# A change to a kernel

A Trainium2 kernel in raw Bass. Each change is traced through the code before it is run; then its result is given, and at the end why.

## The inputs

From the reference program:

~~~python
kernel_name = 'mk_xattn_ffn_d1_seqx_r2_6e580a'
~~~

The reference program's inputs, by name, type and shape:

~~~text
x: float32 [4, 2048, 512]
ctx_1024: float32 [4, 154, 512]
L0_xattn_Wq: float32 [512, 512]
L0_xattn_bq: float32 [512]
L0_xattn_Wk: float32 [512, 512]
L0_xattn_bk: float32 [512]
L0_xattn_Wv: float32 [512, 512]
L0_xattn_bv: float32 [512]
L0_xattn_Wo: float32 [512, 512]
L0_xattn_bo: float32 [512]
L0_ffn_w1: float32 [2048, 512]
L0_ffn_conv_w: float32 [2048, 1, 3]
L0_ffn_conv_b: float32 [2048]
L0_ffn_w2: float32 [512, 2048]
~~~

## The kernel

This version passes the check below. Parts that the changes do not touch are left out, as marked.

~~~python
from contextlib import ExitStack
import concourse.bass as bass
from concourse import mybir
ALU = mybir.AluOpType
ACT = mybir.ActivationFunctionType
AX = mybir.AxisListType
F32 = mybir.dt.float32
F16 = mybir.dt.float16
F8 = mybir.dt.float8e4
P = 128
HALF = 1536.0
ROUND = 1.5 * 2.0 ** 23
WS = 256.0
# ... lines 14 to 16 left out
def build(nc, x, ctx_in, Wq, bq, Wk, bk, Wv, bv, Wo, bo, w1, conv_w, conv_b, w2, out):
    NBATCH, L, D = x.shape
    S = ctx_in.shape[1]
    CH = w1.shape[0]
    HD = 32
    NG = D // P
    J = P // HD
    H = NG * J
    KT = D // P
    CT = CH // P
    TB = 512
    TT = TB // P
    BPB = L // TB
# ... lines 30 to 33 left out
    PAIR = 2 * S
    CG = CT // 4
    NS = NG * (J + 1)
# ... lines 37 to 42 left out
    def at(t, per, k):
        return t * per + k
    with ExitStack() as ctx:
        def sb(name, shape, dt):
            return ctx.enter_context(nc.sbuf_tensor(name, shape, dt))
        def sem(name):
            return ctx.enter_context(nc.semaphore(name))
        identf = sb("identf", [P, P], F32)
        identh = sb("identh", [P, P], F16)
        onesf = sb("onesf", [P, P], F32)
        zmain = sb("zmain", [P, NG, HD], F32)
        ztail = sb("ztail", [P, NG, P], F32)
        sel = sb("sel", [P, NG, P], F32)
        maskq = sb("maskq", [P, 2, 2, S], F16)
        maskk = sb("maskk", [P, S], F16)
        maskt = sb("maskt", [P, S], F16)
        negh = sb("negh", [P, P], F16)
        onesh = sb("onesh", [P, TB], F16)
        mhalf = sb("mhalf", [P, TT], F32)
        WqT = sb("WqT", [P, 2, KT, D], F16)
        WoT = sb("WoT", [P, 2, KT, D], F16)
        w1T = sb("w1T", [P, KT, CH], F8)
        w2T = sb("w2T", [P, CT, D], F8)
        brow = sb("brow", [2, 2, D], F16)
        bias1 = sb("bias1", [P, CT], F32)
        csum2 = sb("csum2", [1, D], F16)
# ... lines 69 to 71 left out
        kB = sb("kB", [P, NG, J * S], F16)
# ... lines 73 to 75 left out
        xr = sb("xr", [P, 4, TT, D], F32)
        xn = sb("xn", [P, TT, D], F32)
        hl = sb("hl", [P, 2, KT, TB], F16)
        qhl = sb("qhl", [P, 2, NG, TB], F16)
        qs = sb("qs", [P, H, TB], F16)
        pexp = sb("pexp", [P, 3, TB], F32)
        osb = sb("osb", [P, NG, TB], F32)
        rz = sb("rz", [P, TB], F32)
# ... lines 84 to 90 left out
        pm = sb("pm", [P, 2, TB], F32)
        r2 = sb("r2", [P, TB], F32)
        dgs = sb("dgs", [P, TT, P], F32)
        dgr = pm[:, 0, :].rearrange("p (i n) -> p i n", i=TT)
# ... lines 95 to 103 left out
        s2 = sb("s2", [P, TT], F32)
        negm = sb("negm", [P, TT, H], F16)
        negmT = sb("negmT", [H, TB], F16)
        ps = ctx.enter_context(nc.psum_tensor("ps", [P, 8, 512], F32))
        A = [ps[:, i, :] for i in range(6)]
        F = [ps[:, 6 + i, :] for i in range(2)]
        def halves(bank, n):
            return bank.bitcast(F16)[:, 0:n]
        def hq(c):
            return h[:, c, :].bitcast(F16)[:, 0:2 * TB:2]
# ... lines 114 to 152 left out
        kb_in = sem("kb_in")
# ... lines 154 to 158 left out
        xt_ok = sem("xt_ok")
        xth = sem("xth")
        xtl = sem("xtl")
        q_ok = sem("q_ok")
        qh_ok = sem("qh_ok")
        ql_ok = sem("ql_ok")
        q_in = sem("q_in")
        sq_ok = sem("sq_ok")
        mx_ok = sem("mx_ok")
        mt_ok = sem("mt_ok")
        mtc = sem("mtc")
        m_in = sem("m_in")
        s_ok = sem("s_ok")
        e_ok = sem("e_ok")
        pv_ok = sem("pv_ok")
        o_ok = sem("o_ok")
        rz_ok = sem("rz_ok")
        rb_ok = sem("rb_ok")
        at_ok = sem("at_ok")
        ah_ok = sem("ah_ok")
        al_ok = sem("al_ok")
        op_ok = sem("op_ok")
        x2_ok = sem("x2_ok")
# ... lines 182 to 197 left out
        pm_ok = sem("pm_ok")
        pmt_ok = sem("pmt_ok")
        fm = sem("fm")
        r2_ok = sem("r2_ok")
        r2c = sem("r2c")
        u_ok = sem("u_ok")
        hq_ok = sem("hq_ok")
        y_ok = sem("y_ok")
        out_ok = sem("out_ok")
# ... lines 207 to 212 stand in the diff
            with eng.Fori(0, NBATCH - 1) as b:
                for j in range(BPB):
                    slot(b * BPB + (BPB - 1 + j), (BPB - 1 + j) % BPB, None, b)
            for s in range(NB - 1, NB + 2):
                slot(s, s % BPB, s // BPB)
        def stages(s):
            if isinstance(s, int):
# ... lines 220 to 222 left out
        def _(sp):
            for i, W in enumerate((Wk, Wv, Wq, Wo)):
                sp.dma_start(wnat[:, i], W.rearrange("(i p) k -> p i k", p=P)).then_inc(w_ld[i], 16)
                if i == 0:
                    sp.dma_start(ctxm, ctx_in[:, 0:P, :].rearrange("b p d -> p b d")).then_inc(ctx_ld, 16)
                    sp.dma_start(ctxt, ctx_in[:, P:S, :].rearrange("b p d -> p b d")).then_inc(ctx_ld, 16)
            for i, b in enumerate((bq, bo, bk, bv)):
                sp.dma_start(osb[0:1, i, :], b.rearrange("(a d) -> a d", a=1)).then_inc(brow_in, 16)
# ... lines 231 to 235 left out
            sp.dma_start(brow[1:2, :, :], low[:, 0:2]).then_inc(biaslo_in, 16)
# ... lines 237 to 267 left out
            def slot(s, m, b_static, b=None):
                do_q, do_a, do_f = stages(s)
# ... lines 270 to 316 left out
        def _(pool):
# ... lines 318 to 369 left out
            def slot(s, m, b_static, b=None):
                do_q, do_a, do_f = stages(s)
# ... lines 372 to 374 left out
                def scale(c):
# ... lines 376 to 389 left out
        def _(pe):
            mm, tp = nc.tensor.matmul, nc.tensor.transpose
            pe.wait_ge(const_ok, CONSTS)
            def split_products(bank, terms, start=True, stop=True):
                n = len(terms)
                for i, (a, b_) in enumerate(terms):
                    r = mm(bank, a, b_, start=start and i == 0, stop=stop and i == n - 1)
                return r
# ... lines 398 to 425 left out
            for k in range(NG):
                for half in range(2):
# ... lines 428 to 430 left out
                    terms = [(WkT[:, a, i, k * P:(k + 1) * P], ctxT[:, c, i, cols])
# ... lines 432 to 435 left out
            for b_ in range(NBATCH):
                for lo_, hi_ in ((0, P), (P, S)):
# ... lines 438 to 442 left out
                    terms = [(ctxT[:, c, i, cols], WvT[:, a, i, :])
# ... lines 444 to 453 left out
            def w_turn(w):
                pe.wait_ge(w_step, 9 * w + 8)
                for c in range(CT):
                    if w or c >= 2:
                        pe.wait_ge(w_out, w * CT + c - 1)
                    bank = halves(F[c % 2], 512)
# ... lines 460 to 472 left out
            def slot(s, m, b_static, b=None):
                do_q, do_a, do_f = stages(s)
# ... lines 475 to 478 left out
                def score(i):
                    gi, j = divmod(i, J + 1)
                    bank = A[i % 3]
# ... lines 482 to 504 left out
                def pv(i):
# ... lines 506 to 527 left out
                def carry(bank):
                    mm(bank[:, 0:2], negh[:], onesh[:, 0:2], start=True, stop=True)
                def mm1_halo():
                    if ffn_before:
                        pe.wait_ge(out_ok, at(s, 4, 4 - 12))
                    pe.wait_ge(edge, at(s, 5, 2 - 10))
                    carry(F[0])
                    for c in range(CT):
                        for k in range(KT):
                            r = mm(F[0][:, 2 * c:2 * c + 2], w1T[:, k, c * P:(c + 1) * P], xe[:, k, :],
                                   start=k == 0, stop=k == KT - 1)
                    r.then_inc(halo_ok, 1)
                def mm1(c):
                    if c == 1:
                        pe.wait_ge(edge, at(s, 5, 4 - 10))
                    elif c >= 2:
                        pe.wait_ge(g_ok, at(s, 2 * CT, 2 * (c - 1) - 4 * CT))
                    if c >= 1:
                        carry(F[(c + 1) % 2])
# ... lines 547 to 642 stand in the diff
                        for i in range(TT):
                            r = tp(bank[:, i * P:(i + 1) * P], hlq(i)[:, k * P:(k + 1) * P], identh[:])
                        r.then_inc(xqt_ok, 1)
                    pe.wait_ge(dgs_ok, at(s, 1, 1))
                    pe.wait_ge(xqc, at(s, KT, KT))
# ... lines 648 to 670 stand in the diff
            slot(0, 0, 0)
            pe.wait_ge(w_step, 9)
            w_sums(1)
            w_turn(1)
            pe.wait_ge(w_step, 18)
            slot(1, 1, 0)
            slot(2, 2, 0)
            with pe.Fori(0, NBATCH - 1) as b:
                for j in range(BPB):
                    slot(b * BPB + (BPB - 1 + j), (BPB - 1 + j) % BPB, None, b)
            for s in range(NB - 1, NB + 2):
                slot(s, s % BPB, s // BPB)
        @block.scalar
        def _(act):
            def copy(o, i, **kw):
                return nc.scalar.activation(o, i, ACT.Copy, **kw)
            n = 0
            for k in range(KT):
                for half in range(2):
                    act.wait_ge(su_tp, n + 1)
                    copy(ctxT[:, 0, k, half * PAIR:(half + 1) * PAIR], A[n % 2][:, 0:PAIR]).then_inc(su_hi, 1)
                    n += 1
            for WT in (WkT, WvT, WqT, WoT):
                for k in range(KT):
                    act.wait_ge(su_tp, n + 1)
                    copy(WT[:, 0, k, :], A[n % 2][:, :], scale=WS).then_inc(su_hi, 1)
# ... lines 697 to 706 left out
            for b_ in range(NBATCH):
                for part, rows in ((0, P), (1, S1)):
# ... lines 709 to 713 left out
                    copy(vsb[0:rows, 2 * part + b_ % 2, :], A[2 + n % 2][0:rows, :], scale=1.0 / WS).then_inc(su_kvh, 1)
                    n += 1
            act.wait_ge(small_in, 32)
            def slot(s, m, b_static, b=None):
                do_q, do_a, do_f = stages(s)
                def exp(i):
                    act.wait_ge(s_ok, at(s, NS, i + 1))
                    if i >= 3:
                        act.wait_ge(pv_ok, at(s, NS, i - 2))
                    nc.scalar.activation(pexp[:, i % 3, :], A[i % 3], ACT.Exp).then_inc(e_ok, 1)
                def o_copy(k):
                    act.wait_ge(pv_ok, at(s, NS, (J + 1) * (k + 1)))
                    if k == 0 and not (isinstance(s, int) and s == 0):
                        act.wait_ge(xqt_ok, at(s, KT, 0))
                    if k == 0 and isinstance(s, int) and s == 0:
                        for q in v_out:
                            act.wait_ge(q, 64)
                    copy(osb[:, k, :], A[3 + 2 * (k % 2)]).then_inc(o_ok, 1)
                def tap0(c):
                    act.wait_ge(g_ok, at(s, 2 * CT, 2 * (c + 1) - 4 * CT))
                    if c == 0:
                        if isinstance(s, int) and s == 2:
                            act.wait_ge(w_tp, 2 * CT)
                        else:
                            act.wait_ge(y_ok, at(s, TT, -2 * TT))
                    nc.scalar.activation(h[:, c, :], g[:, c % 3, 0:TB], ACT.Identity, bias=cb[:, c:c + 1],
                                         scale=cw[:, c, 0:1]).then_inc(c0_ok, 1)
# ... lines 741 to 765 stand in the diff
                        act.wait_ge(u_ok, at(s, CT, -2 * CT))
                    copy(r2[:], F[0]).then_inc(r2c, 1)
# ... lines 768 to 813 stand in the diff
            ve = nc.vector
            dve.wait_ge(const_ok, CONSTS)
            dve.wait_ge(brow_in, 64)
            bl = pm[0:1, :, :].rearrange("p a t -> p (a t)").bitcast(F16).rearrange("p (a t) -> p a t", a=4)
            ve.tensor_scalar(osb[0:1, :, :], osb[0:1, :, :], WS, None, ALU.mult).then_inc(bias_ok, 1)
            dve.wait_ge(bias_ok, 1)
            for a, row in ((0, brow), (2, kvrow)):
                r = ve.tensor_copy(row[0:1, :, :], osb[0:1, a:a + 2, :])
            r.then_inc(bias_ok, 1)
            dve.wait_ge(bias_ok, 2)
            for a, row in ((0, brow), (2, kvrow)):
                r = ve.tensor_tensor(bl[:, a:a + 2], osb[0:1, a:a + 2, :], row[0:1, :, :], ALU.subtract)
            r.then_inc(bias_ok, 1)
            n = 0
            for k in range(KT):
                for half in range(2):
                    dve.wait_ge(su_hi, n + 1)
                    o = slice(half * PAIR, (half + 1) * PAIR)
                    ve.tensor_tensor(ctxT[:, 1, k, o], A[n % 2][:, 0:PAIR], ctxT[:, 0, k, o], ALU.subtract).then_inc(su_lo, 1)
                    n += 1
            for WT in (WkT, WvT, WqT, WoT):
                for k in range(KT):
                    dve.wait_ge(su_hi, n + 1)
                    ve.scalar_tensor_tensor(out=WT[:, 1, k, :], in0=A[n % 2][:, :], scalar=WS, in1=WT[:, 0, k, :],
                                            op0=ALU.mult, op1=ALU.subtract).then_inc(su_lo, 1)
# ... lines 839 to 891 left out
            def slot(s, m, b_static, b=None):
                do_q, do_a, do_f = stages(s)
                mf = m % 2
                mt = (m + 2) % BPB
                def norm1_stats():
                    dve.wait_ge(x_in, at(s, 16, 32))
                    for i in range(TT):
                        r = ve.bn_stats(st1[:, i, :], xr[:, (m + 1) % 4, i, :])
                    r.then_inc(ln1, 1)
                    dve.wait_ge(ln1, at(s, 6, 7))
                    ve.memset(tick[:], 0.0)
                    for i in range(TT):
                        r = ve.bn_aggr(mv1[:, i, :], st1[:, i, :])
                    r.then_inc(ln1, 1)
                    dve.wait_ge(ln1, at(s, 6, 8))
                    ve.tensor_scalar(nw1[:, 0, :], mv1[:, :, 1], EPS, None, ALU.add).then_inc(ln1, 1)
                def norm1():
                    dve.wait_ge(pw1, at(s, 1, 2))
                    rsqrt(ln1, s, 6, 9, nw1)
                    if do_a:
                        dve.wait_ge(xt_ok, at(s, KT, KT))
                    else:
                        for q in k_out:
                            dve.wait_ge(q, 64)
                    for i in range(TT):
                        ve.tensor_scalar(xn[:, i, :], xr[:, (m + 1) % 4, i, :], mv1[:, i, 0:1], nw1[:, 2, i:i + 1],
                                         ALU.subtract, ALU.mult).then_inc(xn_ok, 1)
                def edges():
                    last = mt == BPB - 1
                    r_ = (m + 1) % 2
                    if last:
                        ve.memset(se[:, 1:2], 0.0).then_inc(edge, 1)
                        ve.memset(xe[:, :, 1:2], 0.0).then_inc(edge, 1)
                    else:
                        dve.wait_ge(src, at(s, 1, 0))
                        ve.tensor_copy(se[:, 1:2], srow[:, r_, 0:1]).then_inc(edge, 1)
                        ve.tensor_copy(xe[:, :, 1:2], xqT[:, r_, :, 0:1]).then_inc(edge, 1)
                def halo():
                    dve.wait_ge(halo_ok, at(s, 1, -1))
                    ve.tensor_tensor(gh[:], F[0][:, 0:2 * CT].rearrange("p (c e) -> p c e", e=2),
                                     bias1[:].unsqueeze(2).to_broadcast([P, CT, 2]), ALU.add).then_inc(edge, 1)
                    dve.wait_ge(edge, at(s, 5, 3 - 10))
                    ve.tensor_tensor(gh[:], gh[:], se[:].unsqueeze(1).to_broadcast([P, CT, 2]), ALU.mult).then_inc(edge, 1)
                    dve.wait_ge(edge, at(s, 5, 4 - 10))
                    if mt == BPB - 1:
                        ve.tensor_copy(xe[:, :, 0:1], xqT[:, mf, :, TB - 1:TB])
                        ve.memset(se[:, 0:1], 0.0).then_inc(edge, 1)
                    else:
                        ve.tensor_copy(xe[:, :, 0:1], xqT[:, mf, :, TB - 1:TB])
                        ve.tensor_copy(se[:, 0:1], srow[:, mf, TB - 1:TB]).then_inc(edge, 1)
                def dequant(c):
                    dve.wait_ge(h1_ok, at(s, CT, c + 1 - 2 * CT))
                    if c >= 3:
                        dve.wait_ge(c2_ok, at(s, CT, c - 2 - 2 * CT))
                    ve.scalar_tensor_tensor(out=g[:, c % 3, 1:TB + 1], in0=F[(c + 1) % 2], scalar=bias1[:, c:c + 1],
                                            in1=srow[:, mf, :], op0=ALU.add, op1=ALU.mult).then_inc(g_ok, 1)
                    ve.tensor_copy(g[:, c % 3, 0:TB + 2:TB + 1], gh[:, c, :]).then_inc(g_ok, 1)
                def taps(c):
                    dve.wait_ge(c0_ok, at(s, CT, c + 1 - 2 * CT))
                    ve.scalar_tensor_tensor(out=h[:, c, :], in0=g[:, c % 3, 1:TB + 1], scalar=cw[:, c, 1:2],
                                            in1=h[:, c, :], op0=ALU.mult, op1=ALU.add).then_inc(c1_ok, 1)
                    dve.wait_ge(c1_ok, at(s, CT, c + 1 - 2 * CT))
                    ve.scalar_tensor_tensor(out=h[:, c, :], in0=g[:, c % 3, 2:TB + 2], scalar=cw[:, c, 2:3],
                                            in1=h[:, c, :], op0=ALU.mult, op1=ALU.add).then_inc(c2_ok, 1)
                def absmax(k):
                    dve.wait_ge(si_ok, at(s, CT, 8 * (k + 1) - 2 * CT))
                    if k == 0 and not (isinstance(s, int) and s == 2):
                        dve.wait_ge(r2_ok, at(s, 1, -2))
                    ve.tensor_reduce(pm[:, k, :], h[:, 8 * k:8 * k + 8, :].rearrange("p c t -> p t c"), AX.X, ALU.max,
                                     apply_absolute_value=True).then_inc(pm_ok, 1)
                def scales2():
                    dve.wait_ge(pmt_ok, at(s, 1, -1))
                    ve.tensor_reduce(qm2[:, 0, :], ps[:, 6:8, :].rearrange("p b (i n) -> p (b i) n", n=2 * P),
                                     AX.X, ALU.max).then_inc(fm, 1)
                    dve.wait_ge(fm, at(s, 6, 1 - 12))
                    ve.tensor_scalar(qm2[:, 1, :], qm2[:, 0, :], EPS, None, ALU.max).then_inc(fm, 1)
                    dve.wait_ge(fm, at(s, 6, 2 - 12))
                    ve.reciprocal(qm2[:, 2, :], qm2[:, 1, :]).then_inc(fm, 1)
                    ve.tensor_scalar(s2[:], qm2[:, 1, :], mw[:, 1, 3:4], None, ALU.mult).then_inc(fm, 1)
                    dve.wait_ge(fm, at(s, 6, 4 - 12))
                    ve.tensor_scalar(qm2[:, 3, :], qm2[:, 2, :], QMAX, None, ALU.mult).then_inc(fm, 1)
                    dve.wait_ge(fm, at(s, 6, 5 - 12))
# ... lines 974 to 1017 stand in the diff
                    r.then_inc(ln2, 1)
                    dve.wait_ge(ln2, at(s, 11, 1))
                    ve.memset(tick[:], 0.0)
                    for i in range(TT):
                        r = ve.bn_aggr(mv2[:, i, :], st2[:, i, :])
# ... lines 1023 to 1034 stand in the diff
                    for i in range(TT):
                        r = ve.tensor_scalar(osb[:, i, :], xr[:, m, i, :], mv2[:, i, 0:1], nw2[:, 2, i:i + 1],
                                             ALU.subtract, ALU.mult)
                    r.then_inc(ln2, 1)
                    dve.wait_ge(ln2, at(s, 11, 7))
                    ve.tensor_reduce(qm1[:, 0, :], osb[:], AX.X, ALU.max, apply_absolute_value=True).then_inc(ln2, 1)
                    dve.wait_ge(ln2, at(s, 11, 8))
                    ve.tensor_scalar(qm1[:, 1, :], qm1[:, 0, :], EPS, None, ALU.max).then_inc(ln2, 1)
                    dve.wait_ge(ln2, at(s, 11, 9))
                    ve.reciprocal(qm1[:, 2, :], qm1[:, 1, :])
                    ve.tensor_scalar(qm1[:, 0, :], qm1[:, 1, :], mw[:, 0, 3:4], None, ALU.mult).then_inc(ln2, 1)
                    dve.wait_ge(ln2, at(s, 11, 10))
                    ve.tensor_scalar(qm1[:, 3, :], qm1[:, 2, :], QMAX, None, ALU.mult).then_inc(ln2, 1)
                    dve.wait_ge(ln2, at(s, 11, 11))
                    for i in range(TT):
                        ve.tensor_scalar(hlq(i), osb[:, i, :], qm1[:, 3, i:i + 1], HALF, ALU.mult, ALU.add).then_inc(xq_ok, 1)
                    if not (isinstance(s, int) and s == 0):
                        dve.wait_ge(sr_ok, at(s, 1, 0))
# ... lines 1053 to 1074 stand in the diff
            ternary(1)
            slot(1, 1, 0)
            slot(2, 2, 0)
            with dve.Fori(0, NBATCH - 1) as b:
                for j in range(BPB):
                    slot(b * BPB + (BPB - 1 + j), (BPB - 1 + j) % BPB, None, b)
            for s in range(NB - 1, NB + 2):
                slot(s, s % BPB, s // BPB)
_INS = ["x", "ctx_1024", "L0_xattn_Wq", "L0_xattn_bq", "L0_xattn_Wk", "L0_xattn_bk", "L0_xattn_Wv", "L0_xattn_bv",
        "L0_xattn_Wo", "L0_xattn_bo", "L0_ffn_w1", "L0_ffn_conv_w", "L0_ffn_conv_b", "L0_ffn_w2"]
def kernel(**inputs):
# ... lines 1086 to 1090 left out
    for name in _INS:
        a = np.ascontiguousarray(inputs[name])
        arrays[f"in_{name}"] = a
        args.append(nc.dram_tensor(f"in_{name}", a.shape, mybir.dt.from_np(a.dtype), kind="ExternalInput").ap())
# ... lines 1095 to 1098 left out
~~~

## The check

Each version is built for the chip and then run in the instruction-level simulator with its race detector on. The run must end, and the outputs must be finite and agree with the reference within bounds. A version can fail by a data race, a semaphore race, a deadlock, NaN or inf, wrong values, a read of memory that it has not written, or a refusal by the build. The simulator fills memory that was never written with NaN and refuses most reads of bytes that still belong to an earlier tile. The race detector takes semaphore waits and drains, with what follows from them, as order. Queue order serves between TensorE's matmuls and transposes, except in the row-tile case below; on another engine it does not order a compute instruction's write after an earlier compute instruction's read, whatever the distance. It also counts as data races, when nothing orders them, two engines on one PSUM bank and 32-partition quadrant, reads included; two matmuls from different row tiles of one tiling mode into one bank and quadrant; and two Pool instructions in which different Q7 cores both read or both write the same 16 partitions, the cores being counted from each operand's start partition. A wait on an engine's compute instruction covers its earlier compute instructions. Most reads of SBUF or PSUM bytes last written under another tensor's name are refused, padding included.

## Change 1, to the kernel above

~~~diff
--- before.py
+++ after.py
@@ -207,6 +207,10 @@
         stored = sem("stored")
         CONSTS = 17 + 3 + 2 + J + NG * (2 + J) + 1
         block = ctx.enter_context(nc.Block())
+        LASTU = 11
+        def score_tiles(c):
+            n = LASTU + 1
+            return range(NS * c // n, NS * (c + 1) // n) if c < n else range(0)
         def slots(eng, slot):
             for s in range(-1, BPB - 1):
                 slot(s, s % BPB, s // BPB)
@@ -547,96 +551,83 @@
                     for k in range(KT):
                         r = mm(F[(c + 1) % 2], w1T[:, k, c * P:(c + 1) * P], xqT[:, m % 2, k, :], start=k == 0, stop=k == KT - 1)
                     r.then_inc(h1_ok, 1)
-                if do_f:
-                    mm1_halo()
-                for G in range(4):
-                    lag = 2
-                    for i in range(G * (J + 1), (G + 1) * (J + 1)):
-                        if do_a:
-                            score(i)
-                            if i >= lag:
-                                pv(i - lag)
-                        if do_f and i % (J + 1) < CG:
-                            mm1(G * CG + i % (J + 1))
-                if do_a:
-                    for i in range(NS - 2, NS):
-                        pv(i)
-                if do_a:
-                    pe.wait_ge(rz_ok, at(s, 1, 1))
-                    pe.wait_ge(o_ok, at(s, NG, NG))
-                    for k in range(NG):
-                        if k >= 2:
-                            pe.wait_ge(at_ok, at(s, NG, k - 1))
-                        mm(A[k % 2], sel[:, k, :], rz[:], start=True, stop=True).then_inc(rb_ok, 1)
-                if do_f:
-                    pe.wait_ge(pm_ok, at(s, 2, 2 - 4))
-                    for i in range(TT):
-                        for k in range(2):
-                            r = tp(F[i // 2][:, (2 * (i % 2) + k) * P:(2 * (i % 2) + k + 1) * P], pm[:, k, i * P:(i + 1) * P], identf[:])
-                    r.then_inc(pmt_ok, 1)
-                if do_f:
-                    pe.wait_ge(fm, at(s, 6, 6 - 12))
-                    for i in range(TT):
-                        r = mm(F[0][:, i * P:(i + 1) * P], onesf[:], dgr[:, i, :], start=True, stop=True)
-                    r.then_inc(r2_ok, 1)
-                if do_a:
-                    for i in range(TT):
-                        if i == 0:
-                            pe.wait_ge(ah_ok, at(s, NG, NG))
-                            pe.wait_ge(al_ok, at(s, NG, NG))
-                        if i >= 2:
-                            pe.wait_ge(x2_ok, at(s, TT, i - 1))
-                        terms = [(hl[:, c, k, i * P:(i + 1) * P], WoT[:, a, k, :])
-                                 for k in range(KT) for a, c in ((0, 0), (0, 1), (1, 0))]
-                        terms.append((onesh[0:2, 0:P], brow[:, 1, :]))
-                        split_products(A[4 + i % 2], terms).then_inc(op_ok, 1)
-                if do_q:
-                    for k in range(KT):
+                def turn_x(ks):
+                    for k in ks:
                         if k == 0:
                             pe.wait_ge(xn_ok, at(s, TT, 2 * TT))
-                        else:
-                            if k >= 2:
-                                pe.wait_ge(xtl, at(s, KT, KT + k - 1))
+                            if do_a:
+                                pe.wait_ge(e_ok, at(s, NS, NS))
+                        if k >= 2:
+                            pe.wait_ge(xtl, at(s, KT, KT + k - 1))
                         for i in range(TT):
-                            r = tp(A[2 + k % 2][:, i * P:(i + 1) * P], xn[:, i, k * P:(k + 1) * P], identf[:])
+                            r = tp(A[k % 2][:, i * P:(i + 1) * P], xn[:, i, k * P:(k + 1) * P], identf[:])
                         r.then_inc(xt_ok, 1)
+                def project_q(k):
+                    if k == 0:
+                        pe.wait_ge(xth, at(s, KT, 2 * KT))
+                        pe.wait_ge(xtl, at(s, KT, 2 * KT))
+                        if do_a:
+                            pe.wait_ge(o_ok, at(s, NG, NG))
+                    if k >= 2:
+                        pe.wait_ge(ql_ok, at(s, NG, NG + k - 1))
+                    terms = [(WqT[:, a, i, k * P:(k + 1) * P], hl[:, c, i, :])
+                             for i in range(KT) for a, c in ((0, 0), (0, 1), (1, 0))]
+                    terms.append((brow[:, 0, k * P:(k + 1) * P], onesh[0:2, :]))
+                    split_products(A[2 + k % 2], terms).then_inc(q_ok, 1)
+                def spread_sums(k):
+                    if k == 0:
+                        pe.wait_ge(rz_ok, at(s, 1, 1))
+                        pe.wait_ge(o_ok, at(s, NG, NG))
+                        if do_q:
+                            pe.wait_ge(xtl, at(s, KT, 2 * KT))
+                    if k >= 2:
+                        pe.wait_ge(at_ok, at(s, NG, k - 1))
+                    mm(A[k % 2], sel[:, k, :], rz[:], start=True, stop=True).then_inc(rb_ok, 1)
+                def project_out(i):
+                    if i == 0:
+                        pe.wait_ge(ah_ok, at(s, NG, NG))
+                        pe.wait_ge(al_ok, at(s, NG, NG))
+                    if i >= 2:
+                        pe.wait_ge(x2_ok, at(s, TT, i - 1))
+                    terms = [(hl[:, c, k, i * P:(i + 1) * P], WoT[:, a, k, :])
+                             for k in range(KT) for a, c in ((0, 0), (0, 1), (1, 0))]
+                    terms.append((onesh[0:2, 0:P], brow[:, 1, :]))
+                    split_products(A[4 + i % 2], terms).then_inc(op_ok, 1)
+                def query_scores(i):
+                    mq = (m + 1) % BPB
+                    if i == 0:
+                        if m == BPB - 1:
+                            pe.wait_ge(kb_in, at(b + 1 if b is not None else b_static + 1, 64, 64))
+                        pe.wait_ge(qh_ok, at(s, NG, 2 * NG))
+                        pe.wait_ge(ql_ok, at(s, NG, 2 * NG))
+                        if do_a:
+                            pe.wait_ge(at_ok, at(s, NG, NG))
                     for k in range(NG):
-                        if k == 0:
-                            pe.wait_ge(xth, at(s, KT, 2 * KT))
-                            pe.wait_ge(xtl, at(s, KT, 2 * KT))
-                            if do_a:
-                                pe.wait_ge(x2_ok, at(s, TT, TT))
-                        if k >= 2:
-                            pe.wait_ge(ql_ok, at(s, NG, NG + k - 1))
-                        terms = [(WqT[:, a, i, k * P:(k + 1) * P], hl[:, c, i, :])
-                                 for i in range(KT) for a, c in ((0, 0), (0, 1), (1, 0))]
-                        terms.append((brow[:, 0, k * P:(k + 1) * P], onesh[0:2, :]))
-                        split_products(A[4 + k % 2], terms).then_inc(q_ok, 1)
-                    if m == BPB - 1:
-                        pe.wait_ge(kb_in, at(b + 1 if b is not None else b_static + 1, 64, 64))
-                    mq = (m + 1) % BPB
-                    n = 0
-                    for i in range(TT):
-                        for k in range(NG):
-                            if n == 0:
-                                pe.wait_ge(qh_ok, at(s, NG, 2 * NG))
-                            if n >= 2:
-                                pe.wait_ge(mx_ok, at(s, 16, 16 + n - 1))
-                            masked = mq == 0 and i < 2
-                            for half in range(2):
-                                bank = A[2 * (n % 2) + half][:, 0:PAIR]
-                                r = mm(bank, qhl[:, 0, k, i * P:(i + 1) * P], kB[:, k, half * PAIR:(half + 1) * PAIR],
-                                       start=True, stop=not masked)
-                                if masked:
-                                    r = mm(bank, identh[:], maskq[:, i].rearrange("p a s -> p (a s)"), start=False, stop=True)
-                            r.then_inc(sq_ok, 1)
-                            n += 1
-                if do_a:
+                        n = i * NG + k
+                        if n >= 2:
+                            pe.wait_ge(mx_ok, at(s, 16, 16 + n - 1))
+                        masked = mq == 0 and i < 2
+                        for half in range(2):
+                            bank = A[2 * (n % 2) + half][:, 0:PAIR]
+                            r = mm(bank, qhl[:, 0, k, i * P:(i + 1) * P], kB[:, k, half * PAIR:(half + 1) * PAIR],
+                                   start=True, stop=not masked)
+                            if masked:
+                                r = mm(bank, identh[:], maskq[:, i].rearrange("p a s -> p (a s)"), start=False, stop=True)
+                        r.then_inc(sq_ok, 1)
+                def turn_maxima():
+                    pe.wait_ge(mx_ok, at(s, 16, 32))
+                    if do_a:
+                        pe.wait_ge(x2_ok, at(s, TT, TT))
+                    bank = halves(A[4], TB)
+                    for i in range(TT):
+                        r = tp(bank[0:H, i * P:(i + 1) * P], negm[:, i, :], identh[:])
+                    r.then_inc(mt_ok, 1)
+                def turn_xq():
                     for k in range(KT):
                         if k == 0:
                             pe.wait_ge(xq_ok, at(s, TT, TT))
                             if do_q:
-                                pe.wait_ge(ql_ok, at(s, NG, 2 * NG))
+                                pe.wait_ge(mtc, at(s, 1, 2))
                         if k >= 2:
                             pe.wait_ge(xqc, at(s, KT, k - 1))
                         bank = halves(A[4 + k % 2], TB)
@@ -648,23 +639,72 @@
                     for i in range(TT):
                         r = mm(A[5][:, i * P:(i + 1) * P], onesf[:], dgs[:, i, :], start=True, stop=True)
                     r.then_inc(sr_ok, 1)
+                def turn_pm():
+                    pe.wait_ge(pm_ok, at(s, 2, 2 - 4))
+                    for i in range(TT):
+                        for k in range(2):
+                            r = tp(F[i // 2][:, (2 * (i % 2) + k) * P:(2 * (i % 2) + k + 1) * P], pm[:, k, i * P:(i + 1) * P], identf[:])
+                    r.then_inc(pmt_ok, 1)
+                def spread_scales():
+                    pe.wait_ge(fm, at(s, 6, 6 - 12))
+                    for i in range(TT):
+                        r = mm(F[0][:, i * P:(i + 1) * P], onesf[:], dgr[:, i, :], start=True, stop=True)
+                    r.then_inc(r2_ok, 1)
+                def mm2(i):
+                    if i == 0:
+                        pe.wait_ge(hq_ok, at(s, CT, -CT))
+                    if i >= 2:
+                        pe.wait_ge(out_ok, at(s, 4, i - 1 - 8))
+                    bank = F[(i + 1) % 2]
+                    mm(bank, negh[0:1, :], csum2[:], start=True, stop=False)
+                    for c in range(CT):
+                        r = mm(bank, hq(c)[:, i * P:(i + 1) * P], w2T[:, c, :], start=False, stop=c == CT - 1)
+                    r.then_inc(y_ok, 1)
+                if do_f:
+                    mm1_halo()
+                for c in range(CT):
+                    if do_a:
+                        for i in score_tiles(c):
+                            score(i)
+                            if i >= 2:
+                                pv(i - 2)
+                        if c == LASTU:
+                            for i in range(NS - 2, NS):
+                                pv(i)
+                    if do_f:
+                        mm1(c)
+                    if do_q and c == 13:
+                        turn_x((0, 1))
                 if do_q:
-                    pe.wait_ge(mx_ok, at(s, 16, 32))
-                    bank = halves(A[4], TB)
-                    for i in range(TT):
-                        r = tp(bank[0:H, i * P:(i + 1) * P], negm[:, i, :], identh[:])
-                    r.then_inc(mt_ok, 1)
-                if do_f:
-                    for i in range(TT):
-                        if i == 0:
-                            pe.wait_ge(hq_ok, at(s, CT, -CT))
-                        if i >= 2:
-                            pe.wait_ge(out_ok, at(s, 4, i - 1 - 8))
-                        bank = F[(i + 1) % 2]
-                        mm(bank, negh[0:1, :], csum2[:], start=True, stop=False)
-                        for c in range(CT):
-                            r = mm(bank, hq(c)[:, i * P:(i + 1) * P], w2T[:, c, :], start=False, stop=c == CT - 1)
-                        r.then_inc(y_ok, 1)
+                    turn_x((2, 3))
+                    for k in range(2):
+                        project_q(k)
+                if do_f:
+                    turn_pm()
+                if do_q:
+                    for k in range(2, NG):
+                        project_q(k)
+                if do_f:
+                    spread_scales()
+                if do_a:
+                    for k in range(NG):
+                        spread_sums(k)
+                for i in range(TT):
+                    if do_a:
+                        project_out(i)
+                    if do_q:
+                        query_scores(i)
+                if do_f:
+                    mm2(0)
+                if do_q:
+                    turn_maxima()
+                if do_f:
+                    mm2(1)
+                    mm2(2)
+                if do_a:
+                    turn_xq()
+                if do_f:
+                    mm2(3)
             slot(-1, BPB - 1, -1)
             w_sums(0)
             w_turn(0)
@@ -741,25 +781,6 @@
                 def silu(c):
                     act.wait_ge(c2_ok, at(s, CT, c + 1 - 2 * CT))
                     nc.scalar.activation(h[:, c, :], h[:, c, :], ACT.Silu).then_inc(si_ok, 1)
-                for G in range(4):
-                    if do_a:
-                        for i in range(G * (J + 1), (G + 1) * (J + 1)):
-                            exp(i)
-                            if do_f and i % (J + 1) < CG:
-                                tap0(G * CG + i % (J + 1))
-                        if G >= 1:
-                            o_copy(G - 1)
-                    elif do_f:
-                        for c in range(G * CG, (G + 1) * CG):
-                            tap0(c)
-                    if do_f and G >= 1:
-                        for c in range((G - 1) * CG, G * CG):
-                            silu(c)
-                if do_a:
-                    o_copy(NG - 1)
-                if do_f:
-                    for c in range(3 * CG, 4 * CG):
-                        silu(c)
                 def r2_copy():
                     act.wait_ge(r2_ok, at(s, 1, -1))
                     if not (isinstance(s, int) and s == 2):
@@ -768,46 +789,63 @@
                 def rounded(c):
                     act.wait_ge(u_ok, at(s, CT, c + 1 - 2 * CT))
                     copy(hq(c), h[:, c, :], bias=HALF).then_inc(hq_ok, 1)
+                def x_high(k):
+                    act.wait_ge(xt_ok, at(s, KT, KT + k + 1))
+                    if k == 0 and (not isinstance(s, int) or s >= 1):
+                        act.wait_ge(op_ok, at(s, TT, 0))
+                    copy(hl[:, 0, k, :], A[k % 2]).then_inc(xth, 1)
+                def q_high(k):
+                    act.wait_ge(q_ok, at(s, NG, NG + k + 1))
+                    if k == 0 and do_a:
+                        act.wait_ge(q_in, at(s, 192, 192))
+                    copy(qhl[:, 0, k, :], A[2 + k % 2], scale=1.0 / WS).then_inc(qh_ok, 1)
+                def at_high(k):
+                    act.wait_ge(at_ok, at(s, NG, k + 1))
+                    if k == 0:
+                        act.wait_ge(q_ok, at(s, NG, 2 * NG) if do_q else at(s, NG, NG))
+                    copy(hl[:, 0, k, :], osb[:, k, :]).then_inc(ah_ok, 1)
+                for c in range(CT):
+                    if do_a:
+                        for i in score_tiles(c):
+                            exp(i)
+                            if i % (J + 1) == 3 and i > J:
+                                o_copy(i // (J + 1) - 1)
+                    if do_f:
+                        tap0(c)
+                    if do_a and c == LASTU + 1:
+                        o_copy(NG - 1)
+                    if do_f and c > LASTU:
+                        for k in range(3 * (c - LASTU - 1), 3 * (c - LASTU)):
+                            silu(k)
+                    if do_q and c >= 14:
+                        x_high(c - 14)
+                if do_f:
+                    for k in range(3 * (CT - 1 - LASTU), CT):
+                        silu(k)
+                if do_q:
+                    x_high(2)
+                    x_high(3)
+                    for k in range(NG):
+                        q_high(k)
+                if do_f:
+                    r2_copy()
                 if do_a:
                     for k in range(NG):
-                        act.wait_ge(at_ok, at(s, NG, k + 1))
-                        if k == 0 and (not isinstance(s, int) or s >= 0):
-                            act.wait_ge(q_ok, at(s, NG, NG))
-                        copy(hl[:, 0, k, :], osb[:, k, :]).then_inc(ah_ok, 1)
-                if do_f:
-                    r2_copy()
-                if do_q:
-                    for k in range(KT):
-                        act.wait_ge(xt_ok, at(s, KT, KT + k + 1))
-                        if k == 0 and do_a:
-                            act.wait_ge(op_ok, at(s, TT, TT))
-                        copy(hl[:, 0, k, :], A[2 + k % 2]).then_inc(xth, 1)
-                if do_f:
-                    for c in range(0, 4):
+                        at_high(k)
+                if do_f:
+                    for c in range(CT):
                         rounded(c)
                 if do_q:
-                    for k in range(NG):
-                        act.wait_ge(q_ok, at(s, NG, NG + k + 1))
-                        if k == 0 and do_a:
-                            act.wait_ge(q_in, at(s, 192, 192))
-                        copy(qhl[:, 0, k, :], A[4 + k % 2], scale=1.0 / WS).then_inc(qh_ok, 1)
-                if do_f:
-                    for c in range(4, 12):
-                        rounded(c)
+                    act.wait_ge(mt_ok, at(s, 1, 2))
+                    if do_a:
+                        act.wait_ge(m_in, at(s, 16, 16))
+                    copy(negmT[:], halves(A[4], TB)[0:H, :]).then_inc(mtc, 1)
                 if do_a:
                     for k in range(KT):
                         act.wait_ge(xqt_ok, at(s, KT, k + 1))
                         copy(xqT[:, m % 2, k, :], halves(A[4 + k % 2], TB)).then_inc(xqc, 1)
                     act.wait_ge(sr_ok, at(s, 1, 1))
                     copy(srow[:, m % 2, :], A[5]).then_inc(src, 1)
-                if do_q:
-                    act.wait_ge(mt_ok, at(s, 1, 2))
-                    if do_a:
-                        act.wait_ge(m_in, at(s, 16, 16))
-                    copy(negmT[:], halves(A[4], TB)[0:H, :]).then_inc(mtc, 1)
-                if do_f:
-                    for c in range(12, 16):
-                        rounded(c)
             slots(act, slot)
         @block.vector
         def _(dve):
@@ -974,44 +1012,41 @@
                     for i in range(TT):
                         r = ve.tensor_scalar(dgr[:, i, :], identf[:], qm2[:, 3, i:i + 1], None, ALU.mult)
                     r.then_inc(fm, 1)
-                if do_f:
-                    edges()
-                    halo()
-                    for c in range(CT):
-                        dequant(c)
-                        if c >= 1:
-                            taps(c - 1)
-                        if c == 13:
-                            absmax(0)
-                    taps(CT - 1)
-                if do_q:
-                    norm1_stats()
-                    norm1()
-                if do_a:
+                def x_low(k):
+                    dve.wait_ge(xth, at(s, KT, KT + k + 1))
+                    ve.tensor_tensor(hl[:, 1, k, :], A[k % 2], hl[:, 0, k, :], ALU.subtract).then_inc(xtl, 1)
+                def q_low(k):
+                    dve.wait_ge(qh_ok, at(s, NG, NG + k + 1))
+                    ve.scalar_tensor_tensor(out=qhl[:, 1, k, :], in0=A[2 + k % 2], scalar=1.0 / WS, in1=qhl[:, 0, k, :],
+                                            op0=ALU.mult, op1=ALU.subtract).then_inc(ql_ok, 1)
+                def reciprocal():
                     dve.wait_ge(pv_ok, at(s, NS, NS))
                     if not (isinstance(s, int) and s == 0):
                         dve.wait_ge(rb_ok, at(s, NG, 0))
                     ve.reciprocal(rz[:], A[4]).then_inc(rz_ok, 1)
-                if do_f:
-                    absmax(1)
-                if do_a:
+                def attention():
+                    for k in range(NG + 1):
+                        if k < NG:
+                            dve.wait_ge(rb_ok, at(s, NG, k + 1))
+                            ve.tensor_tensor(osb[:, k, :], osb[:, k, :], A[k % 2], ALU.mult).then_inc(at_ok, 1)
+                        if k >= 1:
+                            dve.wait_ge(ah_ok, at(s, NG, k))
+                            ve.tensor_tensor(hl[:, 1, k - 1, :], osb[:, k - 1, :], hl[:, 0, k - 1, :],
+                                             ALU.subtract).then_inc(al_ok, 1)
+                def residual(i):
+                    dve.wait_ge(op_ok, at(s, TT, i + 1))
+                    ve.scalar_tensor_tensor(out=xr[:, m, i, :], in0=A[4 + i % 2], scalar=1.0 / WS, in1=xr[:, m, i, :],
+                                            op0=ALU.mult, op1=ALU.add).then_inc(x2_ok, 1)
+                def maxima(i):
                     for k in range(NG):
-                        dve.wait_ge(rb_ok, at(s, NG, k + 1))
-                        ve.tensor_tensor(osb[:, k, :], osb[:, k, :], A[k % 2], ALU.mult).then_inc(at_ok, 1)
-                        dve.wait_ge(ah_ok, at(s, NG, k + 1))
-                        ve.tensor_tensor(hl[:, 1, k, :], osb[:, k, :], hl[:, 0, k, :], ALU.subtract).then_inc(al_ok, 1)
-                if do_f:
-                    scales2()
-                if do_a:
-                    for i in range(TT):
-                        dve.wait_ge(op_ok, at(s, TT, i + 1))
-                        ve.scalar_tensor_tensor(out=xr[:, m, i, :], in0=A[4 + i % 2], scalar=1.0 / WS, in1=xr[:, m, i, :],
-                                                op0=ALU.mult, op1=ALU.add).then_inc(x2_ok, 1)
-                if do_q:
-                    for k in range(KT):
-                        dve.wait_ge(xth, at(s, KT, KT + k + 1))
-                        ve.tensor_tensor(hl[:, 1, k, :], A[2 + k % 2], hl[:, 0, k, :], ALU.subtract).then_inc(xtl, 1)
-                if do_a:
+                        n = i * NG + k
+                        dve.wait_ge(sq_ok, at(s, 16, 16 + n + 1))
+                        if n == 0 and do_a:
+                            dve.wait_ge(mt_ok, at(s, 1, 1))
+                        banks = ps[:, 2 * (n % 2):2 * (n % 2) + 2, 0:PAIR].rearrange("p b (e s) -> p b e s", s=S)
+                        ve.tensor_reduce(negm[:, i, k * J:(k + 1) * J].rearrange("p (b e) -> p b e", b=2), banks,
+                                         AX.X, ALU.max, negate=True).then_inc(mx_ok, 1)
+                def norm2():
                     dve.wait_ge(x2_ok, at(s, TT, TT))
                     for i in range(TT):
                         r = ve.bn_stats(st2[:, i, :], xr[:, m, i, :])
@@ -1023,12 +1058,7 @@
                     r.then_inc(ln2, 1)
                     dve.wait_ge(ln2, at(s, 11, 2))
                     ve.tensor_scalar(nw2[:, 0, :], mv2[:, :, 1], EPS, None, ALU.add).then_inc(ln2, 1)
-                if do_q:
-                    for k in range(NG):
-                        dve.wait_ge(qh_ok, at(s, NG, NG + k + 1))
-                        ve.scalar_tensor_tensor(out=qhl[:, 1, k, :], in0=A[4 + k % 2], scalar=1.0 / WS, in1=qhl[:, 0, k, :],
-                                                op0=ALU.mult, op1=ALU.subtract).then_inc(ql_ok, 1)
-                if do_a:
+                def quantise():
                     dve.wait_ge(pw2, at(s, 1, 1))
                     rsqrt(ln2, s, 11, 3, nw2)
                     dve.wait_ge(al_ok, at(s, NG, NG))
@@ -1053,22 +1083,60 @@
                     for i in range(TT):
                         r = ve.tensor_scalar(dgs[:, i, :], identf[:], qm1[:, 0, i:i + 1], None, ALU.mult)
                     r.then_inc(dgs_ok, 1)
+                def result(i):
+                    dve.wait_ge(y_ok, at(s, TT, i + 1 - 2 * TT))
+                    ve.scalar_tensor_tensor(out=xr[:, (m + 2) % 4, i, :], in0=F[(i + 1) % 2], scalar=s2[:, i:i + 1],
+                                            in1=xr[:, (m + 2) % 4, i, :], op0=ALU.mult, op1=ALU.add).then_inc(out_ok, 1)
+                if do_f:
+                    edges()
+                    halo()
+                for c in range(CT + 2):
+                    if do_f:
+                        if c < CT:
+                            dequant(c)
+                        if c >= 2:
+                            taps(c - 2)
+                    if do_q and c == 6:
+                        norm1_stats()
+                    if do_q and c == 8:
+                        norm1()
+                    if do_a and c == 14:
+                        reciprocal()
+                    if do_q and c == 15:
+                        x_low(0)
+                        x_low(1)
                 if do_q:
-                    n = 0
-                    for i in range(TT):
-                        for k in range(NG):
-                            dve.wait_ge(sq_ok, at(s, 16, 16 + n + 1))
-                            if n == 0 and do_a:
-                                dve.wait_ge(mt_ok, at(s, 1, 1))
-                            banks = ps[:, 2 * (n % 2):2 * (n % 2) + 2, 0:PAIR].rearrange("p b (e s) -> p b e s", s=S)
-                            ve.tensor_reduce(negm[:, i, k * J:(k + 1) * J].rearrange("p (b e) -> p b e", b=2), banks,
-                                             AX.X, ALU.max, negate=True).then_inc(mx_ok, 1)
-                            n += 1
-                if do_f:
-                    for i in range(TT):
-                        dve.wait_ge(y_ok, at(s, TT, i + 1 - 2 * TT))
-                        ve.scalar_tensor_tensor(out=xr[:, (m + 2) % 4, i, :], in0=F[(i + 1) % 2], scalar=s2[:, i:i + 1],
-                                                in1=xr[:, (m + 2) % 4, i, :], op0=ALU.mult, op1=ALU.add).then_inc(out_ok, 1)
+                    x_low(2)
+                    x_low(3)
+                if do_f:
+                    absmax(0)
+                if do_q:
+                    q_low(0)
+                if do_f:
+                    absmax(1)
+                if do_q:
+                    q_low(1)
+                if do_f:
+                    scales2()
+                if do_q:
+                    q_low(2)
+                    q_low(3)
+                if do_a:
+                    attention()
+                for i in range(TT):
+                    if do_a:
+                        residual(i)
+                    if do_q:
+                        maxima(i)
+                if do_a:
+                    norm2()
+                if do_f:
+                    result(0)
+                if do_a:
+                    quantise()
+                if do_f:
+                    for i in range(1, TT):
+                        result(i)
             slot(-1, BPB - 1, -1)
             ternary(0)
             slot(0, 0, 0)
~~~

### Trace

1. Hunks in diff order.
- Hunk 1 adds `LASTU = 11` and `score_tiles(c)`.
- Hunk 2 (TensorE) moves `turn_x` to A0/A1 and `project_q` to A2/A3. With hunk 3 it interleaves `project_out` (A4/A5) with `query_scores` (A0 to A3) and puts `turn_maxima` (A4) before `turn_xq` (A4/A5).
- Hunk 3 issues those stages: `turn_x((0, 1))` falls at c = 13, and `mm2` is split around `turn_maxima` and `turn_xq`.
- Hunks 4 and 5 (ScalarE) regroup exp, tap0, silu and o_copy, move `x_high` and `q_high` before `at_high`, and put the `mtc` copy before the `xqT` copies.
- Hunks 6 to 9 (VectorE) lag taps by two, put norm1 at c = 6 and 8, the reciprocal at c = 14 and `x_low` at c = 15, pipeline attention, and put `result(0)` before `quantise`.

2. Sizes. `xr` and the explicit slots give BPB = 4. The score transposes and 512-wide banks fit D = 512, so KT = NG = 4, J = 4, NS = 20, H = 16. `w_out` and the `silu` ranges fit CT = 16. `score_tiles` gives 0; 1,2; 3,4; 5; 6,7; 8,9; 10; 11,12; 13,14; 15; 16,17; 18,19 for c = 0 to 11, and nothing after. Every tile occurs once.

3. Does the score/exp/pv chain stall? ScalarE does `o_copy(0)` after exp(8), `o_copy(1)` after exp(13), `o_copy(2)` after exp(18) and `o_copy(3)` at c = 12. `o_copy(0)` waits `pv_ok` 5, and pv(4) follows score(6) on TensorE. Group 2 of pv begins with pv(10), behind score(12), by which time `o_copy(0)` can run. pv(18) and pv(19) are issued at c = 11 before `mm1(11)`, so `o_copy(3)` is met.

4. The FFN ring. `dequant(c)` writes g[c%3] after `c2_ok` reaches c-2, meaning taps(c-3), issued in iteration c-1. At c = 3 that is taps(0) from iteration 2; at c = 15 it is taps(12) from iteration 14. taps(c-2) waits `c0_ok` c-1, and tap0 waited on both g increments. `mm1(c)` waits dequant(c-2) for its F bank. The lag neither races nor blocks.

5. The early norm1. At c = 8 VectorE waits `pw1` and `xt_ok` at(s,KT,KT), which is the total of the previous slot. Could Pool run this slot's scales first? Previously norm1 already preceded `absmax(1)` and `scales2`, so Pool had to serve `pw1` before scales that depend on r2. The SyncE load behind `x_in` is left out; its exact place cannot be seen.

6. x transposes. TensorE at c = 13 waits `xn_ok` (from c = 8) and `e_ok` NS, so A0/A1 have been read by exp. ScalarE does `x_high(0)` at c = 14 and `x_high(1)` at c = 15. Before `x_high(1)` it needs tap0(15) and silu(9..11), that is dequant(15) and taps(11), all before `x_low` in VectorE's c = 15. `turn_x(2)` waits one `x_low`. `x_high(2)` needs silu(12..15), whose taps(15) are issued at c = 17 before `x_low(2)`. The loop closes without a cycle.

7. q projection. `project_q(0)` waits `xth`, `xtl` and `o_ok` NG; A2 was freed through `e_ok` and A3 through `o_ok`. Then `turn_pm` waits for `absmax(1)`, which stands after `q_low(0)`; `q_low(0)` needs only `project_q(0)`. `project_q(2)` comes after `turn_pm` and waits `ql_ok` 1. `scales2` waits `pmt_ok`, then `q_low(2)`. ScalarE does q_high 0 to 3 and then `r2_copy`; TensorE issues `spread_scales` after `project_q(3)`. The orders agree.

8. hl now serves x first and attention second. `at_high(0)` waits `q_ok` 2*NG, so `project_q` has read hl. `x_high(0)` waits `op_ok` of the previous slot. Slot 0 omits that wait, but slot -1's `project_q` reads hl; is that open? `xt_ok` in slot 0 comes from TensorE after that projection, and PE matmuls complete in program order, as the Trainium skill states on its TensorE page. `al` writes hl[:,1] behind `ah_ok`. No overlap remains.

9. `spread_sums` on A0/A1 waits `rz_ok`, `o_ok` and `xtl` 2*KT; with k >= 2, `at_ok` k-1. attention(k) multiplies, then subtracts for k-1 after `ah_ok` k. ScalarE's `at_high(k)` needs only `at_ok` k+1, and for k = 0 also `q_ok`, so the offset makes progress. At the last trip, k = 4, only the subtraction is left.

10. Output and query scores. `project_out` i = 0 uses A4 (freed by `rz_ok`) and i = 1 uses A5 (`o_ok`); i = 2 waits `x2_ok` 1. `query_scores(0)` waits `ql_ok` 2*NG for A2/A3 and `at_ok` NG for A0/A1. n = 2 waits `mx_ok` 17, and VectorE's maxima(0) starts right after residual(0). With slot -1, A0/A1 are freed by `xtl` before `project_q`. `kb_in` depends on a hidden load; the printed lines show only that it stands before the same reads.

11. A4 and A5 at slot end. `turn_maxima` waits `x2_ok` TT and `mx_ok` 32; `turn_xq` waits `mtc` 2 and `xq_ok`. Before the change `mtc` followed the `src` copy on ScalarE, so an `mtc` wait could also cover A5; now it does not. Does slot s+1 write A5 while `srow` is still being copied? A pv that reads pexp must follow its exp. exp stands after `src` on ScalarE, and a wait on its `e_ok` covers earlier ScalarE instructions. pv's wait lines are left out, but A5's first pv group (gi = 1) starts at pv(5), behind several exps whose pexp it uses. No printed line shows a race.

12. F banks. `mm2(0)` takes F1 after `hq_ok` for all 16, hence after `r2_copy` and `scales2`. `mm2(1)` takes F0, read by `r2_copy`, which precedes rounded on ScalarE. `mm2(2)` waits `out_ok` 1, given by `result(0)` before `quantise`. `turn_xq` waits `quantise`, which waits `pw2` from norm2. `mm2(3)` waits `out_ok` 2 from `result(1)`, and that needs `mm2(1)`, issued before `turn_xq`. Whichever of `pw2` and the scales Pool does first, norm2 precedes `result(0)` and needs no scale. No cycle.

13. Other reuse.
- `pm` is rewritten after `r2_ok` of the previous slot.
- osb is rewritten after `al_ok`, and by the next `o_copy(0)` after `xqt_ok`.
- qhl: `q_high` waits `q_in`, and `q_ok` puts it after the old query scores.
- negm waits `mt_ok`; negmT waits `m_in`.
- xqT and srow are rewritten only after this slot's `mm1` and dequant, by way of `xqt_ok` and `dgs_ok`.
- Where a slot has attention but no query (s = NB-1), `at_high` asks `q_ok` NG, already reached, and `spread_sums` has `o_ok`, which covers the exps.

14. Weighing. The riskiest new access is hl shared by x and attention inside one slot, closed by `act.wait_ge(q_ok, at(s, NG, 2 * NG) if do_q else at(s, NG, NG))`. Next is the early wait on `x_in`, where hidden SyncE order could make a stall. Arithmetic is unchanged, and operands keep their engines and dtypes. The forecast is that the version passes, with a hang as the main residual risk.

Verdict before the run: it passes the check (chance of passing: 77 in 100).

### Result

The version passed the check.

## Why change 1 passed

A near version deadlocked:

~~~text
DeadlockException: Deadlock detected!
simulate(): machine quiescent with 56 timeline(s) still parked — deadlock:
  core 0 I-184: parked on SemWait { wait: SyncWait { sync_type: semaphore, id: 136, ant_name: Some("qh_ok"), wait_mode: sem_ge_imm, wait_value: Some(16), wait_reg: None }, receive_overhead_ns: 0 }
  core 0 I-2548: parked on SemWait { wait: SyncWait { sync_type: semaphore, id: 134, ant_name: Some("xtl"), wait_mode: sem_ge_imm, wait_value: Some(13), wait_reg: None }, receive_overhead_ns: 29 }
~~~

From that version to this one:

~~~diff
--- before.py
+++ after.py
@@ -552,6 +552,6 @@
                         r = mm(F[(c + 1) % 2], w1T[:, k, c * P:(c + 1) * P], xqT[:, m % 2, k, :], start=k == 0, stop=k == KT - 1)
                     r.then_inc(h1_ok, 1)
-                def turn_x():
-                    for k in range(KT):
+                def turn_x(ks):
+                    for k in ks:
                         if k == 0:
                             pe.wait_ge(xn_ok, at(s, TT, 2 * TT))
@@ -675,6 +675,7 @@
                         mm1(c)
                     if do_q and c == 13:
-                        turn_x()
+                        turn_x((0, 1))
                 if do_q:
+                    turn_x((2, 3))
                     for k in range(2):
                         project_q(k)
@@ -818,10 +819,11 @@
                             silu(k)
                     if do_q and c >= 14:
-                        x_high(2 * (c - 14))
-                        x_high(2 * (c - 14) + 1)
+                        x_high(c - 14)
                 if do_f:
                     for k in range(3 * (CT - 1 - LASTU), CT):
                         silu(k)
                 if do_q:
+                    x_high(2)
+                    x_high(3)
                     for k in range(NG):
                         q_high(k)
~~~

The easiest place to break was TensorE's wait for a bank inside the `mm1` loop. `turn_x` waits `pe.wait_ge(xtl, at(s, KT, KT + k - 1))` for k >= 2. VectorE raises that count with `x_low(0)` at `if do_q and c == 15:`, after `dequant(15)`, which waits for `mm1(15)`.

The near version called `turn_x()` over all `range(KT)` at c = 13. Its k = 2 therefore stood before `mm1(14)`. The message fits: `xtl` at 13 is 4*2 + 4 + 1, so slot 2, k = 2, the first slot with FFN work.

By the code, with `mm1(14)` unissued, VectorE stops at `dequant(14)` and ScalarE at `tap0(14)`, before `x_high(0)`. `x_low(0)` can then never run. The `qh_ok` wait for 16 (4*2 + 8, all four `q_high` of slot 2) is a downstream victim, likely in a left-out queue.

Here `turn_x((0, 1))` needs no `xtl` at c = 13. `turn_x((2, 3))` comes after `mm1(15)`, so VectorE can reach `x_low(0)` and `x_low(1)`. The rule is in the code: an in-order queue must not wait for a result that needs its own later instruction.

The trace in hindsight. The forecast was right. Step 1 miscounts the hunks: the diff has eight, and VectorE's are 6 to 8, not 6 to 9. Step 6 decided it: it placed `x_low` behind dequant(15) and noted "`turn_x(2)` waits one `x_low`". It closed the cycle without saying that `turn_x((2, 3))` follows `mm1(15)`, the fact that matters. Step 14 instead ranked the sharing of `hl` and the `x_in` wait as riskiest; the near run shows the `xtl` wait was the tight spot.

Steps 5, 10 and 11 rested partly on left-out lines: the Pool and SyncE order, the `kb_in` load and the waits in `pv`. The pass settles them for this run in the simulator, not for the chip.

To carry over. When a stage is moved inside another stage's loop, follow each wait in it to the engine that raises the semaphore, and check that this engine does not first need a later trip of the same loop from the waiting queue. Splitting the stage where its first bank-reuse wait begins is such a place to check.
